# PSUM bank reallocation in the MLP phase: double-buffered mean/rstd broadcasts, two hidden-layer banks, relocated GRN sum, and earlier GRN square-root scheduling

A Trainium2 kernel in raw Bass, reviewed for correctness before it was run.

## The reference

~~~python
import numpy as np
import jax
import jax.numpy as jnp
def _softmax(x, axis=-1):
    return jax.nn.softmax(x, axis=axis)
def _gelu(x):
    return jax.nn.gelu(x, approximate=True)
def _silu(x):
    return jax.nn.silu(x)
def _sigmoid(x):
    return jax.nn.sigmoid(x)
def _layernorm(x, axis=-1, eps=1e-05):
    m = jnp.mean(x, axis=axis, keepdims=True)
    v = jnp.var(x, axis=axis, keepdims=True)
    return (x - m) / jnp.sqrt(v + eps)
def _scatter_add(tgt, idx, src, axis=0):
    return tgt.at[idx].add(src)
def _segment_sum(src, seg, n):
    return jax.ops.segment_sum(src, seg, n)
kernel_name = 'mk_conv_seq_d2_conv_nchw384_r4_2826e3'
def setup_inputs(seed: int=0):
    np.random.seed(seed)
    _w = jnp.asarray
    def _rec_inputs():
        import jax
        import jax.numpy as jnp
        _gk = jax.random.key(seed)
        x = -0.000357 + 1 * jax.random.normal(jax.random.fold_in(_gk, 1), (16, 96, 56, 56), jnp.float32)
        return x
    x = _rec_inputs()
    def _L0_conv_setup():
        import jax, jax.numpy as jnp
        import numpy as np
        DIM = 96
        HID = 4 * DIM
        EPS = 1e-06
        GRN_EPS = 1e-06
        def _block(x, dw_w, dw_b, ln_w, ln_b, w1, b1, grn_gamma, grn_beta, w2, b2):
            identity = x
            y = jax.lax.conv_general_dilated(x, dw_w, window_strides=(1, 1), padding=((3, 3), (3, 3)), dimension_numbers=('NCHW', 'OIHW', 'NCHW'), feature_group_count=DIM)
            y = y + dw_b[None, :, None, None]
            y = jnp.transpose(y, (0, 2, 3, 1))
            mu = jnp.mean(y, axis=-1, keepdims=True)
            var = jnp.mean(jnp.square(y - mu), axis=-1, keepdims=True)
            y = (y - mu) * jax.lax.rsqrt(var + EPS) * ln_w + ln_b
            y = jnp.einsum('bhwc,cd->bhwd', y, w1) + b1
            y = jax.nn.gelu(y, approximate=False)
            gx = jnp.sqrt(jnp.sum(jnp.square(y), axis=(1, 2), keepdims=True))
            nx = gx / (jnp.mean(gx, axis=-1, keepdims=True) + GRN_EPS)
            y = grn_gamma * (y * nx) + grn_beta + y
            y = jnp.einsum('bhwd,dc->bhwc', y, w2) + b2
            return identity + jnp.transpose(y, (0, 3, 1, 2))
        key = jax.random.key(seed)
        ks = jax.random.split(key, 8)
        x = jax.random.normal(ks[0], (16, DIM, 56, 56), dtype=jnp.float32)
        dw_w = jax.random.normal(ks[1], (DIM, 1, 7, 7), dtype=jnp.float32) * 0.02
        dw_b = jnp.zeros((DIM,), dtype=jnp.float32)
        ln_w = jnp.ones((DIM,), dtype=jnp.float32)
        ln_b = jnp.zeros((DIM,), dtype=jnp.float32)
        w1 = jax.random.normal(ks[2], (DIM, HID), dtype=jnp.float32) * 0.02
        b1 = jnp.zeros((HID,), dtype=jnp.float32)
        grn_gamma = jnp.zeros((HID,), dtype=jnp.float32)
        grn_beta = jnp.zeros((HID,), dtype=jnp.float32)
        w2 = jax.random.normal(ks[3], (HID, DIM), dtype=jnp.float32) * 0.02
        b2 = jnp.zeros((DIM,), dtype=jnp.float32)
        return {'x': x, 'dw_w': dw_w, 'dw_b': dw_b, 'ln_w': ln_w, 'ln_b': ln_b, 'w1': w1, 'b1': b1, 'grn_gamma': grn_gamma, 'grn_beta': grn_beta, 'w2': w2, 'b2': b2}
    _L0_conv_all = _L0_conv_setup()
    _L0_conv_in = {k: v for k, v in _L0_conv_all.items() if k in ('dw_w', 'dw_b', 'ln_w', 'ln_b', 'w1', 'b1', 'grn_gamma', 'grn_beta', 'w2', 'b2')}
    del _L0_conv_all
    def _L1_conv_setup():
        import jax, jax.numpy as jnp
        import numpy as np
        DIM = 96
        FRACTION = 16
        INTEGER = 16
        WEIGHT_BITS = 5
        SHIFT_MIN = -(2 ** (WEIGHT_BITS - 1) - 2)
        def _ste(x, qx):
            return x + jax.lax.stop_gradient(qx - x)
        def _clampabs(w, mn, mx):
            return jnp.sign(w) * jnp.clip(jnp.abs(w), mn, mx)
        def _round_power_of_2(w):
            shift = jnp.round(jnp.log2(jnp.maximum(jnp.abs(w), 1e-30)))
            return jnp.sign(w) * jnp.exp2(shift)
        def _round_to_fixed(x, fraction=FRACTION, integer=INTEGER):
            delta = 2.0 ** (-fraction)
            bound = 2.0 ** (integer - 1)
            return jnp.clip(jnp.floor(x / delta) * delta, -bound, bound - 1)
        key = jax.random.key(seed)
        k1, k2, k3 = jax.random.split(key, 3)
        x = jax.random.normal(k1, (32, DIM, 56, 56), dtype=jnp.float32)
        weight = jax.random.normal(k2, (DIM, 1, 3, 3), dtype=jnp.float32) * 0.1
        bias = jax.random.normal(k3, (DIM,), dtype=jnp.float32) * 0.01
        return {'x': x, 'weight': weight, 'bias': bias}
    _L1_conv_all = _L1_conv_setup()
    _L1_conv_in = {k: v for k, v in _L1_conv_all.items() if k in ('weight', 'bias')}
    del _L1_conv_all
    return {'x': x, 'L0_conv_dw_w': _L0_conv_in['dw_w'], 'L0_conv_dw_b': _L0_conv_in['dw_b'], 'L0_conv_ln_w': _L0_conv_in['ln_w'], 'L0_conv_ln_b': _L0_conv_in['ln_b'], 'L0_conv_w1': _L0_conv_in['w1'], 'L0_conv_b1': _L0_conv_in['b1'], 'L0_conv_grn_gamma': _L0_conv_in['grn_gamma'], 'L0_conv_grn_beta': _L0_conv_in['grn_beta'], 'L0_conv_w2': _L0_conv_in['w2'], 'L0_conv_b2': _L0_conv_in['b2'], 'L1_conv_weight': _L1_conv_in['weight'], 'L1_conv_bias': _L1_conv_in['bias']}
def reference(x, L0_conv_dw_w, L0_conv_dw_b, L0_conv_ln_w, L0_conv_ln_b, L0_conv_w1, L0_conv_b1, L0_conv_grn_gamma, L0_conv_grn_beta, L0_conv_w2, L0_conv_b2, L1_conv_weight, L1_conv_bias):
    import jax
    import jax.numpy as jnp
    def _L0_conv_ref(x, dw_w, dw_b, ln_w, ln_b, w1, b1, grn_gamma, grn_beta, w2, b2):
        import jax, jax.numpy as jnp
        import numpy as np
        DIM = 96
        HID = 4 * DIM
        EPS = 1e-06
        GRN_EPS = 1e-06
        def _block(x, dw_w, dw_b, ln_w, ln_b, w1, b1, grn_gamma, grn_beta, w2, b2):
            identity = x
            y = jax.lax.conv_general_dilated(x, dw_w, window_strides=(1, 1), padding=((3, 3), (3, 3)), dimension_numbers=('NCHW', 'OIHW', 'NCHW'), feature_group_count=DIM)
            y = y + dw_b[None, :, None, None]
            y = jnp.transpose(y, (0, 2, 3, 1))
            mu = jnp.mean(y, axis=-1, keepdims=True)
            var = jnp.mean(jnp.square(y - mu), axis=-1, keepdims=True)
            y = (y - mu) * jax.lax.rsqrt(var + EPS) * ln_w + ln_b
            y = jnp.einsum('bhwc,cd->bhwd', y, w1) + b1
            y = jax.nn.gelu(y, approximate=False)
            gx = jnp.sqrt(jnp.sum(jnp.square(y), axis=(1, 2), keepdims=True))
            nx = gx / (jnp.mean(gx, axis=-1, keepdims=True) + GRN_EPS)
            y = grn_gamma * (y * nx) + grn_beta + y
            y = jnp.einsum('bhwd,dc->bhwc', y, w2) + b2
            return identity + jnp.transpose(y, (0, 3, 1, 2))
        return _block(x, dw_w, dw_b, ln_w, ln_b, w1, b1, grn_gamma, grn_beta, w2, b2)
    def _L1_conv_ref(x, weight, bias):
        import jax, jax.numpy as jnp
        import numpy as np
        DIM = 96
        FRACTION = 16
        INTEGER = 16
        WEIGHT_BITS = 5
        SHIFT_MIN = -(2 ** (WEIGHT_BITS - 1) - 2)
        def _ste(x, qx):
            return x + jax.lax.stop_gradient(qx - x)
        def _clampabs(w, mn, mx):
            return jnp.sign(w) * jnp.clip(jnp.abs(w), mn, mx)
        def _round_power_of_2(w):
            shift = jnp.round(jnp.log2(jnp.maximum(jnp.abs(w), 1e-30)))
            return jnp.sign(w) * jnp.exp2(shift)
        def _round_to_fixed(x, fraction=FRACTION, integer=INTEGER):
            delta = 2.0 ** (-fraction)
            bound = 2.0 ** (integer - 1)
            return jnp.clip(jnp.floor(x / delta) * delta, -bound, bound - 1)
        w = _ste(weight, _clampabs(weight, 2.0 ** SHIFT_MIN, 1.0))
        w = _ste(w, _round_power_of_2(w))
        xq = _ste(x, _round_to_fixed(x))
        bq = _ste(bias, _round_to_fixed(bias))
        out = jax.lax.conv_general_dilated(xq, w, window_strides=(1, 1), padding=((1, 1), (1, 1)), feature_group_count=DIM, dimension_numbers=('NCHW', 'OIHW', 'NCHW'))
        return out + bq[None, :, None, None]
    def _gn(v, G=32, eps=1e-05):
        B_, C_, H_, W_ = v.shape
        g = v.reshape(B_, G, C_ // G, H_, W_)
        m = jnp.mean(g, axis=(2, 3, 4), keepdims=True)
        s = jnp.var(g, axis=(2, 3, 4), keepdims=True)
        return ((g - m) / jnp.sqrt(s + eps)).reshape(v.shape)
    def _ln_c(v, eps=1e-06):
        m = jnp.mean(v, axis=1, keepdims=True)
        s = jnp.var(v, axis=1, keepdims=True)
        return (v - m) / jnp.sqrt(s + eps)
    def _ln_t(v, eps=1e-05):
        m = jnp.mean(v, axis=-1, keepdims=True)
        s = jnp.var(v, axis=-1, keepdims=True)
        return (v - m) / jnp.sqrt(s + eps)
    def _to_tokens(v):
        B_, C_, H_, W_ = v.shape
        return v.reshape(B_, C_, H_ * W_).transpose(0, 2, 1)
    def _from_tokens(t, like):
        B_, C_, H_, W_ = like.shape
        return t.transpose(0, 2, 1).reshape(B_, C_, H_, W_)
    x = _L0_conv_ref(x, L0_conv_dw_w, L0_conv_dw_b, L0_conv_ln_w, L0_conv_ln_b, L0_conv_w1, L0_conv_b1, L0_conv_grn_gamma, L0_conv_grn_beta, L0_conv_w2, L0_conv_b2)
    x = _L1_conv_ref(x, L1_conv_weight, L1_conv_bias)
    return x
_drawn_inputs = setup_inputs
def setup_inputs(seed=0):
    import zlib
    import numpy as np
    out = dict(_drawn_inputs(seed))
    spreads = {'L0_conv_dw_b': (0.0, 0.318),
     'L0_conv_ln_w': (1.0, 0.6),
     'L0_conv_ln_b': (0.0, 0.8),
     'L0_conv_b1': (0.0, 0.329),
     'L0_conv_grn_gamma': (0.0, 0.8),
     'L0_conv_grn_beta': (0.0, 0.1),
     'L0_conv_b2': (0.0, 0.1)}
    factors = {}
    for name, (base, spread) in spreads.items():
        noise = np.random.default_rng([zlib.crc32(name.encode()), seed]).standard_normal(out[name].shape)
        drawn = base * np.exp(spread * noise) if base else spread * noise
        out[name] = jnp.asarray(drawn.astype(out[name].dtype))
    for name, factor in factors.items():
        out[name] = (out[name] * factor).astype(out[name].dtype)
    return out
~~~

## The kernel before

This version passed the check below.

Parts that the change does not touch are left out, as marked.

~~~python
from contextlib import ExitStack
import numpy as np
import concourse.bass as bass
from concourse import mybir
ALU = mybir.AluOpType
ACT = mybir.ActivationFunctionType
AX = mybir.AxisListType
F32 = mybir.dt.float32
F32R = mybir.dt.float32r
BF16 = mybir.dt.bfloat16
I32 = mybir.dt.int32
U32 = mybir.dt.uint32
NIMG, C, H, W = 16, 96, 56, 56
HID = 4 * C
HW = H * W
PAIR = 2 * W
NPAIR = H // 2
JP = NPAIR + 1
CB = 4
RUN = 4 * W
NRUN = H // 4
CR = CB * NRUN
CM = 2 * CR
NI2 = NIMG // 2
IG = 4
G = NIMG // IG
NBATCH = C // CB
NBODY = NBATCH // 2
HALO = 2
SLOTS = NPAIR + 2 * HALO
NPIX = NIMG * NPAIR
NCOL = NIMG * JP
LSTEP = 64
TW = 2 * LSTEP
LPAD = LSTEP
CH = 448
NCH = HW // CH
MT = HID // 128
FIX = 65536.0
LN_EPS = 1e-6
GRN_EPS = 1e-6
Z_USES = ((NCH + 1) // 2, NCH // 2)
LEAD = 2
SQ_SPLIT = 4
SQ_WIDE = SQ_SPLIT * CH
def need(eng, sem, value):
    if isinstance(value, int) and value <= 0:
        return
# ... lines 49 to 55 left out
def build(nc, x, dw_w, dw_b, ln_w, ln_b, w1, b1, grn_gamma, grn_beta, w2, b2, cw, cb, out):
    y_dram = nc.dram_tensor("y_scratch", (NIMG, C, H, W), F32)
    z_dram = nc.dram_tensor("z_scratch", (NIMG, C, H, W), F32)
    st_dram = nc.dram_tensor("stats_scratch", (6, NIMG, HW), BF16)
    lines_a = [nc.dram_tensor(f"lines_a{n}", (LPAD + C * TW * 4 + TW + LPAD,), F32) for n in range(2)]
    lines_c = [nc.dram_tensor("lines_c", (LPAD + C * TW * 2 + TW + LPAD,), F32)]
    with ExitStack() as ctx:
        def sb(name, shape, dt=F32):
            return ctx.enter_context(nc.sbuf_tensor(name, shape, dt))
        def sem(name):
            return ctx.enter_context(nc.semaphore(name))
# ... lines 67 to 93 left out
        ARENA, ARENA_R = 28672, 16384
# ... lines 95 to 143 left out
        mlp, mlp_r = Carve(arena, ARENA), Carve(arena_r, ARENA_R)
        yraw = mlp_r(C, 2, HW).bitcast(F32)
        rows = mlp_r(6, HW).bitcast(BF16).rearrange("q (s n) -> q s n", s=2)
        yh = mlp_r(C + 1, HW)
        yl = mlp_r(C + 1, HW)
        ct = mlp(C, 3, CH)
        xr = mlp(C, HW)
        hid = mlp(128, 2, MT, HW)
        vt = mlp(C, 2, CH)
        rt = mlp(C, 2, CH).bitcast(I32)
        dt_ = mlp(C, 2, CH)
        zt = mlp(C, 4, CH)
        sqd = mlp(128, SQ_WIDE // 2).bitcast(BF16)
        BANK = 512
        psum = ctx.enter_context(nc.psum_tensor("psum", [128, 8, BANK], F32))
        bank = [psum[:, i, :] for i in range(8)]
        p_in, p_conv = bank[0:2], bank[2:4]
        p_back = [psum[:, 4:6, :], psum[:, 6:8, :]]
        p_stat = [psum[:, 0:2, :], psum[:, 2:4, :]]
        p_h, p_grn, p_mean, p_rstd, p_o = bank[0:3], bank[3], bank[4], bank[5], bank[6:8]
        small_in = sem("small_in")
        consts = sem("consts")
        prep = sem("prep")
        prep_step = sem("prep_step")
        halo = sem("halo")
        lines_made = sem("lines_made")
        lines_out = sem("lines_out")
        w1_made = sem("w1_made")
        b1_mm = sem("b1_mm")
        b1_made = sem("b1_made")
        stages = {}
        for k in "ac":
            stages[k] = {n: sem(f"{k}_{n}") for n in ("x0", "x1", "t0", "t1", "tin", "xh", "xt", "conv", "yt", "back", "out", "st0", "st1")}
        wel = sem("wel")
        m2_done = sem("m2_done")
        var_ready = sem("var_ready")
        root_ready = sem("root_ready")
        ones_row = sem("ones_row")
# ... lines 182 to 188 left out
        r_in = [sem("r_in0"), sem("r_in1")]
        bc_done = sem("bc_done")
        cen_done = sem("cen_done")
        scale_done = sem("scale_done")
        yh_ready = sem("yh_ready")
        yn_ready = sem("yn_ready")
        h_done = sem("h_done")
        gelu_done = sem("gelu_done")
        sq_act = sem("sq_act")
        ss_ready = sem("ss_ready")
        gx_ready = sem("gx_ready")
        gsum_done = sem("gsum_done")
        grn_step = sem("grn_step")
        w2_ready = sem("w2_ready")
        o_done = sem("o_done")
# ... lines 204 to 215 left out
        def bodies(eng, body, peeled=1):
            for it in range(peeled):
                body(it, it == 0, False)
            with eng.Fori(peeled, NBODY - 1) as it:
                body(it, False, False)
# ... lines 221 to 234 left out
        NSMALL = 12
        block = ctx.enter_context(nc.Block())
        @block.sync
        def _(sp):
            for dst, src in ((wa, dw_w.rearrange("c o h w -> c (o h w)")),
# ... lines 240 to 249 left out
                             (b2c[:, :], b2.rearrange("(p o) -> p o", o=1))):
                sp.dma_start(dst, src, allow_slow_non_contiguous=True).then_inc(small_in, 16)
            sp.wait_ge(lines_made, 1)
            for n, (lines, made, kt) in enumerate(((lines_a[0], la_h, 4), (lines_a[1], la_l, 4), (lines_c[0], lc, 2))):
# ... lines 254 to 259 left out
            def conv_transfers(S, src, dst, lines, kt):
# ... lines 261 to 265 left out
                def body(it, first, last):
                    for s in range(2):
# ... lines 268 to 272 left out
                        for part, buf in zip(lines, (toep_h, toep_l)):
                          for r in range(2):
                            rows = bass.AP(tensor=part, offset=b * (CB * kt * TW) + LPAD + r * LSTEP - (LSTEP - 1),
                                           ap=[[1, W], [TW, CB * kt], [1, TW]])
                            sp.dma_start(buf[W * r:W * r + W, s, :, 0:kt, :].bitcast(F32), rows).then_inc(S[f"t{s}"], 16)
                        if not (isinstance(b, int) and b < 3):
                            store(b - 3, 1 - s)
# ... lines 280 to 291 left out
            def load_y(i, p):
                need(sp, scale_done, NCH * (i - 1))
                sp.dma_start(yraw[:, p, :], y_v[i]).then_inc(y_in[p], 16)
                sp.dma_start(rows[:, p, :], st_dram.ap().rearrange("q i t -> i q t")[i]).then_inc(r_in[p], 16)
            def load_x(i, t):
                need(sp, v_ready, NCH * (i - 1) + t + 1)
                sp.dma_start(xr[:, CH * t:CH * t + CH], x_v[i][:, CH * t:CH * t + CH]).then_inc(x_in[t], 16)
            def store_z(i, p, t):
                sp.wait_ge(z_ready, NCH * i + t + 1)
                sp.dma_start(z_v[i][:, CH * t:CH * t + CH], zt[:, z_slot(p, t), :]).then_inc(z_out[z_slot(p, t)], 16)
            def step(i, p, more_y=True, more_x=True):
                if more_y:
                    load_y(i + 2, p)
# ... lines 305 to 318 left out
            step(NIMG - 3, 1)
            step(NIMG - 2, 0, more_y=False)
            step(NIMG - 1, 1, more_y=False)
            step(NIMG, 0, more_y=False, more_x=False)
            for k in range(4):
                sp.wait_ge(z_out[k], 16 * Z_USES[k % 2] * NIMG // 2)
# ... lines 325 to 329 left out
        def _(pool):
            pool.memset(ident[:, :], 0.0).then_inc(prep, 1)
            pool.iota(rk[:, :].bitcast(I32), pattern=[[1, C]], base=1, channel_multiplier=0).then_inc(prep, 1)
            pool.memset(ones[:, :], 1.0).then_inc(consts, 1)
            pool.memset(pick_m[:, :], 0.0).then_inc(prep, 1)
            pool.memset(pick_r[:, :], 1.0).then_inc(prep, 1)
            pool.memset(halves[:, :], 0.5).then_inc(consts, 1)
            pool.wait_ge(prep, 4)
            pool.memset(pick_m[0:3, :], 1.0).then_inc(consts, 1)
            pool.memset(pick_r[0:3, :], 0.0).then_inc(consts, 1)
            pool.affine_select(out=ident[:, :], in_=ident[:, :], compare_op=ALU.not_equal, fill=1.0,
                               base=0, pattern=[[-1, 128]], channel_multiplier=1).then_inc(consts, 1)
            pool.wait_ge(halo, 1)
            def add(it, first, last):
                for k in range(2 * CB):
                    n = 2 * CB * it + k
                    pool.wait_ge(wel, 3 * n + 3)
                    need(pool, m2_done, n)
                    pool.tensor_tensor(m2, m2, dsq[:, k % 2, :], ALU.add).then_inc(m2_done, 1)
            bodies(pool, add)
            def low(i, p, t):
                n = NCH * i + t
                pool.wait_ge(yh_ready, n + 1)
                need(pool, h_done, MT * (n + 1 - NCH))
                pool.tensor_tensor(yl[0:C, CH * t:CH * t + CH], ct[:, 1 + (t + p) % 2, :], yh[0:C, CH * t:CH * t + CH].bitcast(F32),
                                   ALU.subtract).then_inc(yn_ready, 1)
            def step(i, p):
                fixed = isinstance(i, int)
                if not (fixed and i >= NIMG - 1):
                    for t in range(NCH):
                        low(i + 1, 1 - p, t)
                if not (fixed and i == NIMG):
                    pool.wait_ge(ss_ready, i + 1)
                    pool.tensor_tensor(gx[:, :], ss3[:, :], halves[:, :], ALU.pow).then_inc(gx_ready, 1)
            for t in range(NCH):
                low(0, 0, t)
            steps(pool, step)
        @block.tensor
        def _(pe):
            pe.wait_ge(consts, 5)
            pe.wait_ge(small_in, 16 * NSMALL)
            pe.wait_ge(w1_made, 1)
            nc.tensor.matmul(bank[6][0:C + 1, 0:HID], lnb_last, w1r[0:C], start=True, stop=True)
            for t in range(MT):
                mm = nc.tensor.matmul(bank[7][0:C, 0:1], w2r[:, t, :], bet[:, t:t + 1], start=(t == 0), stop=(t == MT - 1))
            mm.then_inc(b1_mm, 1)
            def conv_stage(S, kt, slot0, parts):
                def tin(b, s, p):
                    n = G * b + s
                    if s == 0:
                        pe.wait_ge(S[f"x{p}"], 16 * (b - p) + 32)
                    need(pe, S["xt"], n - 1)
                    for h in range(2):
                        for i in range(IG // 2):
                            at = CM * (IG // 2 * h + i)
                            mm = nc.tensor.transpose(p_in[s % 2][0:PAIR, at:at + CM],
                                                     xin[:, p, IG // 2 * s + i, PAIR * h:PAIR * h + PAIR], ident[0:CM, 0:CM])
                    mm.then_inc(S["tin"], 1)
                def convolve(b, s, p, then_back):
                    n = CB * b + s
                    if s == 0:
                        loads = 32 * (2 if toep_l in [w for w, _ in parts] else 1)
                        pe.wait_ge(S[f"t{p}"], loads // 2 * (b - p) + loads)
                        pe.wait_ge(S["xt"], G * b + G)
                    need(pe, S["yt"], n - 1)
                    todo = [(k, w, v) for k in range(kt) for w, v in parts]
                    for n, (k, w, v) in enumerate(todo):
                        if then_back and n == len(todo) - 1:
                            back_waits(b - 1, s)
                        mm = nc.tensor.matmul(p_conv[s % 2][:, 0:NCOL], w[:, p, s, k, :],
                                              v[:, p, s, slot0 + k:slot0 + k + JP, :].rearrange("p j i -> p (j i)"),
                                              start=(n == 0), stop=(n == len(todo) - 1))
                    mm.then_inc(S["conv"], 1)
                def back_waits(b, s):
                    if s == 0:
                        pe.wait_ge(S["yt"], CB * b + CB)
                    need(pe, S["out"], G * b + s - 1)
                def back(b, s, p):
                    for n in range(IG):
                        i, h = divmod(n, 2)
                        i += IG // 2 * s
                        for r in range(2):
                            q = LSTEP * (1 - r)
                            mm = nc.tensor.transpose(p_back[s % 2][0:CM, 1 - r, LSTEP * n:LSTEP * n + LSTEP],
                                                     yt[q:q + LSTEP, p, i, (h + 1 - r) % 2].rearrange("p g m -> p (g m)"),
                                                     ident[q:q + LSTEP, q:q + LSTEP])
# ... lines 416 to 418 left out
                def body(it, first, last):
                    for p in range(2):
                        b = 2 * it + p
                        for s in range(G):
                            if not (last and p == 1):
                                tin(b + 1, s, 1 - p)
                            convolve(b, s, p, not (first and p == 0))
                            if not (first and p == 0):
                                back(b - 1, s, 1 - p)
                bodies(pe, body)
                for s in range(G):
                    back_waits(NBATCH - 1, s)
                    back(NBATCH - 1, s, 1)
            pe.wait_ge(b1_made, 2)
            conv_stage(stages["a"], 4, 0, ((toep_h, xt_h), (toep_h, xt_l), (toep_l, xt_h)))
            pe.wait_ge(stages["a"]["out"], C)
            pe.wait_ge(stat_in, 1)
            for q, v in enumerate((mean_in, rstd_in)):
                for g in range(G):
                    for r in range(2):
                        a = LSTEP * (1 - r)
                        mm = nc.tensor.transpose(p_stat[q][0:IG * NPAIR, 1 - r, LSTEP * g:LSTEP * g + LSTEP],
                                                 v[a:a + LSTEP, IG * NPAIR * g:IG * NPAIR * (g + 1)], ident[a:a + LSTEP, a:a + LSTEP])
            mm.then_inc(stat_t, 1)
            pe.wait_ge(stat_split, 1)
            def bcast(i, p, t):
                if t == 0:
                    pe.wait_ge(r_in[p], 8 * (i - p) + 16)
                need(pe, scale_done, NCH * i + t)
                nc.tensor.matmul(p_mean[0:C, 0:CH], pick_m[:, :], rows[:, p, CH * t:CH * t + CH], start=True, stop=True)
                nc.tensor.matmul(p_rstd[0:C, 0:CH], pick_r[:, :], rows[:, p, CH * t:CH * t + CH], start=True, stop=True).then_inc(bc_done, 1)
            def up(i, p, t):
                pe.wait_ge(yn_ready, NCH * i + t + 1)
                for m in range(MT):
                    need(pe, gelu_done, MT * (NCH * i + t) + m + 1 - MT)
                    w, cols = slice(128 * m, 128 * m + 128), slice(CH * t, CH * t + CH)
                    nc.tensor.matmul(p_h[m][:, 0:CH], w1h[:, w], yh[:, cols], start=True, stop=False)
                    nc.tensor.matmul(p_h[m][:, 0:CH], w1h[:, w], yl[:, cols], start=False, stop=False)
                    nc.tensor.matmul(p_h[m][:, 0:CH], w1l[:, w], yh[:, cols], start=False, stop=True).then_inc(h_done, 1)
            def down(i, p, t):
                if t == 0:
                    pe.wait_ge(w2_ready, i + 1)
                need(pe, v_ready, NCH * i + t - 1)
                k = (t + p) % 2
                for m in range(MT):
                    mm = nc.tensor.matmul(p_o[k][0:C, 0:CH], w2s[:, p, m, :], hid[:, p, m, CH * t:CH * t + CH],
                                          start=(m == 0), stop=(m == MT - 1))
                mm.then_inc(o_done, 1)
            def step(i, p):
                fixed = isinstance(i, int)
                head, tail = fixed and i == 0, fixed and i == NIMG
                ahead = not (fixed and i >= NIMG - 1)
                for t in range(NCH + LEAD):
                    if head and t < NCH - 1:
                        bcast(0, 0, t + 1)
                    if t < NCH and not tail:
                        up(i, p, t)
                    if t == 0 and not head:
                        pe.wait_ge(gx_ready, i)
                        nc.tensor.matmul(p_grn[:, 0:MT], ones[:, :], gx[:, :], start=True, stop=True).then_inc(gsum_done, 1)
                    if t >= LEAD and not head:
                        down(i - 1, 1 - p, t - LEAD)
                        if ahead:
                            bcast(i + 1, 1 - p, t - LEAD)
                if head:
                    for t in range(NCH):
                        bcast(1, 1, t)
            pe.wait_ge(ones_row, 1)
            bcast(0, 0, 0)
            steps(pe, step)
            pe.wait_ge(v_ready, NCH * NIMG)
            conv_stage(stages["c"], 2, 1, ((toep_h, xt_h), (toep_h, xt_l)))
        @block.scalar
        def _(act):
            act.wait_ge(small_in, 16 * NSMALL)
            act.wait_ge(halo, 1)
            def conv_stage(S, bias, scale, rows_too):
                def xt_copy(b, s, p):
                    act.wait_ge(S["tin"], G * b + s + 1)
                    if s == 0:
                        need(act, S["conv"], CB * (b - 1))
                    for h in range(2):
                        ins = nc.scalar.activation(tile_group(xt_h, p, s, h), bank_group(s, h), ACT.Identity)
                    ins.then_inc(S["xh"], 1)
                def yt_copy(b, s, p):
                    n = CB * b + s
                    act.wait_ge(S["conv"], n + 1)
                    if s == 0:
                        need(act, S["back"], G * (b - 1))
                    if S is stages["a"]:
                        need(act, wel, 3 * (n - 2 * CB) + 1)
                    cols = p_conv[s % 2][:, 0:NCOL].rearrange("p (j i g) -> p i g j", i=NI2, g=2)
                    to = yt[:, p].rearrange("p i q g (c m) -> p q i g c m", c=CB)[:, :, :, :, s, :]
                    for part, q, shift in ((slice(0, TW), 1, 0), (slice(0, LSTEP), 0, 0), (slice(LSTEP, TW), 0, 1)):
                        j = q + 2 * shift
                        ins = nc.scalar.activation(to[part, q], cols[part, :, :, j:j + 2 * NRUN - 1:2], ACT.Identity,
                                                   bias=bias[part, bass.ds(n, 1)], scale=scale)
                    ins.then_inc(S["yt"], 1)
                def out_copy(b, s, p):
                    act.wait_ge(S["back"], G * b + s + 1)
                    if s == 0:
                        need(act, S[f"st{p}"], 16 * (b - p))
                    nc.scalar.activation(rows_group(p, s), forwards(p_back[s % 2][0:CM], IG), ACT.Identity).then_inc(S["out"], 1)
                for s in range(G):
                    xt_copy(0, s, 0)
                def body(it, first, last):
                    for p in range(2):
                        b = 2 * it + p
                        for s in range(G):
                            if not (last and p == 1):
                                xt_copy(b + 1, s, 1 - p)
                            yt_copy(b, s, p)
                            if rows_too and not (first and p == 0):
                                out_copy(b - 1, s, 1 - p)
                bodies(act, body)
                if rows_too:
                    for s in range(G):
                        out_copy(NBATCH - 1, s, 1)
            conv_stage(stages["a"], bias_a, 1.0, True)
            def squares(i, p, m, part):
                t0, t1 = ((0, SQ_SPLIT), (SQ_SPLIT, NCH))[part]
                act.wait_ge(gelu_done, MT * (NCH * i + t1 - 1) + m + 1)
                need(act, sq_act, 2 * MT * i + MT * part + m)
                nc.scalar.activation(sqd[:, 0:CH * (t1 - t0)], hid[:, p, m, CH * t0:CH * t1], ACT.Square,
                                     accum_out=ss[:, p, m, part:part + 1]).then_inc(sq_act, 1)
            act.wait_ge(var_ready, 1)
            nc.scalar.activation(root, var, ACT.Sqrt).then_inc(root_ready, 1)
            def step(i, p):
                fixed = isinstance(i, int)
                head, tail = fixed and i == 0, fixed and i == NIMG
                for t in range(NCH + LEAD):
                    if t < NCH and not tail:
                        if t == 0:
                            need(act, o_done, NCH * (i - 1))
                        for m in range(MT):
                            n = MT * (NCH * i + t) + m
                            act.wait_ge(h_done, n + 1)
                            nc.scalar.activation(hid[:, p, m, CH * t:CH * t + CH], p_h[m][:, 0:CH], ACT.Gelu).then_inc(gelu_done, 1)
                        if SQ_SPLIT <= t:
                            squares(i, p, t - SQ_SPLIT, 0)
                        if t == NCH - 1:
                            for m in range(MT):
                                squares(i, p, m, 1)
            steps(act, step)
            act.wait_ge(halo, 2)
            conv_stage(stages["c"], bias_c, -1.0 / FIX, False)
        @block.vector
        def _(dve):
            chain_sem = prep_step
            chain = [0]
            def link(ins):
                chain[0] += 1
                ins.then_inc(chain_sem, 1)
                dve.wait_ge(chain_sem, chain[0])
            def clear_halos():
                dve.memset(xt_h.rearrange("p a b c d -> p (a b c d)").bitcast(F32), 0.0)
# ... lines 575 to 584 left out
            link(dve.reciprocal(rk[:, :], ck[:, :]))
            link(dve.tensor_scalar(ck[:, :], rk[:, :], -1.0, 1.0, ALU.mult, ALU.add))
            dve.wait_ge(small_in, 16 * NSMALL)
            for dy in range(7):
# ... lines 589 to 592 left out
            link(dve.tensor_copy(la_h.bitcast(F32R), la))
            link(dve.tensor_tensor(la_l.bitcast(F32R), la, la_h, ALU.subtract))
            dve.sem_inc(lines_made, 1)
            link(dve.tensor_scalar(wc1.bitcast(U32), wc.bitcast(U32), 0x7FFFFFFF, None, ALU.bitwise_and))
# ... lines 597 to 599 left out
            link(dve.tensor_scalar(wc2, wc, 0.0, None, ALU.not_equal))
            link(dve.tensor_tensor(wc1, wc1, wc2, ALU.mult))
            link(dve.tensor_tensor(wc1, wc1, wc, ALU.subtract))
            link(dve.tensor_tensor(wc1, wc1, wc, ALU.add))
            link(dve.tensor_scalar(wc2, wc1, float(np.sqrt(2.0)), None, ALU.mult))
            link(dve.tensor_scalar(wc3.bitcast(U32), wc2.bitcast(U32), 0xFF800000, None, ALU.bitwise_and))
            link(dve.tensor_tensor(wc3, wc3, wc1, ALU.subtract))
            link(dve.tensor_tensor(wc3, wc3, wc1, ALU.add))
            for dy in range(3):
                for dx in range(3):
# ... lines 610 to 625 left out
            link(dve.tensor_copy(w1h[:, :], w1g))
            dve.tensor_tensor(w1l[:, :], w1g, w1h[:, :].bitcast(F32), ALU.subtract).then_inc(b1_made, 1)
            link(dve.tensor_tensor(cvec[:, :], bank[7][0:C, 0:1], b2c[:, :], ALU.add))
            dve.tensor_scalar(cvec[:, :], cvec[:, :], FIX, None, ALU.mult).then_inc(b1_made, 1)
            A = stages["a"]
            def runs(v):
                return v.rearrange("p (a m) -> p a m", m=NRUN)
            def low_part(S, b, s, p):
                n = G * b + s
                dve.wait_ge(S["xh"], n + 1)
                for h in range(2):
                    ins = dve.tensor_tensor(tile_group(xt_l, p, s, h), bank_group(s, h), tile_group(xt_h, p, s, h).bitcast(F32), ALU.subtract)
                ins.then_inc(S["xt"], 1)
            def conv_stage(S, update):
                for s in range(G):
                    low_part(S, 0, s, 0)
                def body(it, first, last):
                    for p in range(2):
                        b = 2 * it + p
                        for s in range(G):
                            if not (last and p == 1):
                                low_part(S, b + 1, s, 1 - p)
                            update(b, s, p)
                bodies(dve, body)
            def update(b, s, p):
                n = CB * b + s
                dve.wait_ge(A["yt"], n + 1)
                need(dve, wel, 3 * n)
                dve.tensor_tensor(runs(dev), yt[:, p].rearrange("p i q g (c m) -> p (i q g) c m", c=CB)[:, :, s], runs(mean), ALU.subtract).then_inc(wel, 1)
                dve.wait_ge(wel, 3 * n + 1)
                dve.scalar_tensor_tensor(out=mean, in0=dev, scalar=rk[:, bass.ds(n, 1)], in1=mean, op0=ALU.mult, op1=ALU.add).then_inc(wel, 1)
                need(dve, m2_done, n - 1)
                dve.scalar_tensor_tensor(out=dsq[:, s % 2, :], in0=dev, scalar=ck[:, bass.ds(n, 1)], in1=dev, op0=ALU.mult, op1=ALU.mult).then_inc(wel, 1)
            conv_stage(A, update)
            dve.wait_ge(wel, 3 * C)
            dve.wait_ge(m2_done, C)
            dve.tensor_scalar(var, m2, 1.0 / C, LN_EPS, ALU.mult, ALU.add).then_inc(var_ready, 1)
            def in_order(to, v):
                to = to.rearrange("p (i g m h) -> p h i g m", i=NI2, g=2, h=2)
# ... lines 665 to 672 left out
            link(dve.reciprocal(rstd, root))
            link(dve.tensor_tensor(dsq[:, 0, :], rstd, rstd, ALU.mult))
            link(dve.tensor_tensor(dsq[:, 0, :], dsq[:, 0, :], var, ALU.mult))
            link(dve.tensor_scalar(dsq[:, 0, :], dsq[:, 0, :], -0.5, 1.5, ALU.mult, ALU.add))
            link(dve.tensor_tensor(rstd, rstd, dsq[:, 0, :], ALU.mult))
            in_order(rstd_in, rstd).then_inc(stat_in, 1)
            dve.wait_ge(stat_t, 1)
            for q in range(2):
                v = forwards(p_stat[q][0:IG * NPAIR], G)
                link(dve.tensor_copy(res1.rearrange("p (g h w) -> p g h w", g=G, h=2), v))
                link(dve.tensor_copy(stb[:, 3 * q, :], res1))
                link(dve.tensor_tensor(res2, res1, stb[:, 3 * q, :], ALU.subtract))
                link(dve.tensor_copy(stb[:, 3 * q + 1, :], res2))
                link(dve.tensor_tensor(res1, res2, stb[:, 3 * q + 1, :], ALU.subtract))
                link(dve.tensor_copy(stb[:, 3 * q + 2, :], res1))
            dve.sem_inc(stat_split, 1)
            def centre(i, p, t):
                dve.wait_ge(bc_done, NCH * i + t + 1)
                if t == 0:
                    dve.wait_ge(y_in[p], 8 * (i - p) + 16)
                dve.tensor_tensor(ct[:, 0, :], yraw[:, p, CH * t:CH * t + CH], p_mean[0:C, 0:CH], ALU.subtract).then_inc(cen_done, 1)
            def scale(i, p, t):
                dve.wait_ge(cen_done, NCH * i + t + 1)
                need(dve, yn_ready, NCH * i + t - 1)
                dve.tensor_tensor(ct[:, 1 + (t + p) % 2, :], ct[:, 0, :], p_rstd[0:C, 0:CH], ALU.mult).then_inc(scale_done, 1)
            def high(i, p, t):
                dve.wait_ge(scale_done, NCH * i + t + 1)
                need(dve, h_done, MT * (NCH * (i - 1) + t + 1))
                dve.tensor_copy(yh[0:C, CH * t:CH * t + CH], ct[:, 1 + (t + p) % 2, :]).then_inc(yh_ready, 1)
            def normalise(i, p, t):
                for stage in (centre, scale, high):
                    stage(i, p, t)
            def grn_sums(i, p):
                dve.wait_ge(sq_act, 2 * MT * (i + 1))
                dve.tensor_reduce(ss3[:, :], ss[:, p, :, :], AX.X, ALU.add).then_inc(ss_ready, 1)
            def grn_scale(i, p):
                n = 5 * i
                dve.wait_ge(gsum_done, i + 1)
                dve.tensor_reduce(gsum[:, :], p_grn[:, 0:MT], AX.X, ALU.add).then_inc(grn_step, 1)
                dve.wait_ge(grn_step, n + 1)
                dve.tensor_scalar(gden[:, :], gsum[:, :], 1.0 / HID, GRN_EPS, ALU.mult, ALU.add).then_inc(grn_step, 1)
                dve.wait_ge(grn_step, n + 2)
                dve.reciprocal(grec[:, :], gden[:, :]).then_inc(grn_step, 1)
                dve.wait_ge(grn_step, n + 3)
                dve.scalar_tensor_tensor(out=gnx[:, :], in0=gx[:, :], scalar=grec[:, 0:1], in1=gam[:, :], op0=ALU.mult, op1=ALU.mult).then_inc(grn_step, 1)
                dve.wait_ge(grn_step, n + 4)
                dve.tensor_scalar(gsc[:, :], gnx[:, :], FIX, FIX, ALU.mult, ALU.add).then_inc(grn_step, 1)
                dve.wait_ge(grn_step, n + 5)
                for m in range(MT):
                    ins = dve.tensor_scalar(w2s[:, p, m, :], w2r[:, m, :], gsc[:, m:m + 1], None, ALU.mult)
                ins.then_inc(w2_ready, 1)
            def residual(i, p, t):
                n = NCH * i + t
                dve.wait_ge(o_done, n + 1)
                dve.wait_ge(x_in[t], 16 * i + 16)
                dve.scalar_tensor_tensor(out=vt[:, (t + p) % 2, :], in0=xr[:, CH * t:CH * t + CH], scalar=FIX,
                                         in1=p_o[(t + p) % 2][0:C, 0:CH], op0=ALU.mult, op1=ALU.add).then_inc(v_ready, 1)
            def nearest(i, p, t):
                k = (t + p) % 2
                dve.wait_ge(v_ready, NCH * i + t + 1)
                dve.tensor_scalar(rt[:, k, :], vt[:, k, :], cvec[:, 0:1], FIX * 32767.0, ALU.add, ALU.min).then_inc(r_ready, 1)
            def above(i, p, t):
                k = (t + p) % 2
                dve.wait_ge(r_ready, NCH * i + t + 1)
                dve.scalar_tensor_tensor(out=dt_[:, k, :], in0=vt[:, k, :], scalar=cvec[:, 0:1], in1=rt[:, k, :],
                                         op0=ALU.add, op1=ALU.subtract).then_inc(d_ready, 1)
            def floor_of(i, p, t):
                k = (t + p) % 2
                dve.wait_ge(d_ready, NCH * i + t + 1)
                need(dve, z_out[z_slot(p, t)], 8 * Z_USES[t % 2] * (i - p) + 16 * (t // 2))
                dve.scalar_tensor_tensor(out=zt[:, z_slot(p, t), :], in0=dt_[:, k, :], scalar=0.0, in1=rt[:, k, :],
                                         op0=ALU.is_lt, op1=ALU.subtract).then_inc(z_ready, 1)
            def step(i, p):
                fixed = isinstance(i, int)
                head, tail = fixed and i == 0, fixed and i == NIMG
                ahead = not (fixed and i >= NIMG - 1)
                if head:
                    for t in range(1, NCH):
                        normalise(0, 0, t)
                    for t in range(NCH):
                        normalise(1, 1, t)
                    grn_sums(i, p)
                    return
                grn_scale(i - 1, 1 - p)
                if not (fixed and i == 1):
                    for stage in (residual, nearest, above, floor_of):
                        stage(i - 2, p, NCH - 1)
                for t in range(NCH):
                    if t == NCH - 1 and not tail:
                        grn_sums(i, p)
                    for norm, rnd in ((centre, residual), (scale, nearest), (high, above), (None, floor_of)):
                        if norm and ahead:
                            norm(i + 1, 1 - p, t)
                        if t > 0:
                            rnd(i - 1, 1 - p, t - 1)
                if tail:
                    for stage in (residual, nearest, above, floor_of):
                        stage(i - 1, 1 - p, NCH - 1)
            dve.memset(yh[C:C + 1, :].bitcast(F32), 1.0)
            dve.memset(yl[C:C + 1, :].bitcast(F32), 0.0).then_inc(ones_row, 1)
            normalise(0, 0, 0)
            steps(dve, step)
            dve.wait_ge(z_ready, NCH * NIMG)
            for k in range(4):
                dve.wait_ge(z_out[k], 16 * Z_USES[k % 2] * NIMG // 2)
            dve.wait_ge(sq_act, 2 * MT * NIMG)
            link(clear_halos())
            dve.sem_inc(halo, 1)
            S = stages["c"]
            def out_copy(b, s, p):
                dve.wait_ge(S["back"], G * b + s + 1)
                if s == 0:
                    need(dve, S[f"st{p}"], 16 * (b - p))
                dve.tensor_copy(rows_group(p, s), forwards(p_back[s % 2][0:CM], IG)).then_inc(S["out"], 1)
            def last_batch(b, s, p):
                if not (isinstance(b, int) and b == 0):
                    out_copy(b - 1, s, 1 - p)
            conv_stage(S, last_batch)
            for s in range(G):
                out_copy(NBATCH - 1, s, 1)
_INS = ["x", "L0_conv_dw_w", "L0_conv_dw_b", "L0_conv_ln_w", "L0_conv_ln_b", "L0_conv_w1", "L0_conv_b1",
        "L0_conv_grn_gamma", "L0_conv_grn_beta", "L0_conv_w2", "L0_conv_b2", "L1_conv_weight", "L1_conv_bias"]
def kernel(**inputs):
# ... lines 796 to 798 left out
    from concourse.bass_utils import run_bass_kernel_spmd as _run
    nc = _bacc.Bacc("TRN2", target_bir_lowering=False, num_devices=1)
    arrays, args = {}, []
    for name in _INS:
        a = _np.ascontiguousarray(inputs[name])
        arrays[f"in_{name}_dram"] = a
        args.append(nc.dram_tensor(f"in_{name}_dram", a.shape, _mybir.dt.from_np(a.dtype), kind="ExternalInput").ap())
    args.append(nc.dram_tensor("out_0_dram", (NIMG, C, H, W), F32, kind="ExternalOutput").ap())
# ... lines 807 to 810 left out
~~~

## The change

The MLP phase gives the mean and rstd broadcasts two PSUM banks each, so the tensor engine can broadcast the next chunk while the vector engine still reads the current one. To free the banks, the up-projection rotates over two banks instead of three. The three-column GRN sum moves into the unused tail columns of the second output bank. The GRN square root, and for image 0 also the GRN sum of squares, are issued one chunk earlier, and broadcasts go ahead of down-projections, to shorten the stall at each image boundary.

~~~diff
--- before.py
+++ after.py
@@ -159,9 +159,10 @@
         bank = [psum[:, i, :] for i in range(8)]
         p_in, p_conv = bank[0:2], bank[2:4]
         p_back = [psum[:, 4:6, :], psum[:, 6:8, :]]
         p_stat = [psum[:, 0:2, :], psum[:, 2:4, :]]
-        p_h, p_grn, p_mean, p_rstd, p_o = bank[0:3], bank[3], bank[4], bank[5], bank[6:8]
+        p_h, p_mean, p_rstd, p_o = bank[0:2], bank[2:4], bank[4:6], bank[6:8]
+        p_grn = bank[7][:, CH:CH + MT]
         small_in = sem("small_in")
         consts = sem("consts")
         prep = sem("prep")
         prep_step = sem("prep_step")
@@ -354,14 +355,14 @@
                 pool.tensor_tensor(yl[0:C, CH * t:CH * t + CH], ct[:, 1 + (t + p) % 2, :], yh[0:C, CH * t:CH * t + CH].bitcast(F32),
                                    ALU.subtract).then_inc(yn_ready, 1)
             def step(i, p):
                 fixed = isinstance(i, int)
-                if not (fixed and i >= NIMG - 1):
-                    for t in range(NCH):
+                for t in range(NCH):
+                    if t == NCH - 1 and not (fixed and i == NIMG):
+                        pool.wait_ge(ss_ready, i + 1)
+                        pool.tensor_tensor(gx[:, :], ss3[:, :], halves[:, :], ALU.pow).then_inc(gx_ready, 1)
+                    if not (fixed and i >= NIMG - 1):
                         low(i + 1, 1 - p, t)
-                if not (fixed and i == NIMG):
-                    pool.wait_ge(ss_ready, i + 1)
-                    pool.tensor_tensor(gx[:, :], ss3[:, :], halves[:, :], ALU.pow).then_inc(gx_ready, 1)
             for t in range(NCH):
                 low(0, 0, t)
             steps(pool, step)
         @block.tensor
@@ -443,19 +444,20 @@
             pe.wait_ge(stat_split, 1)
             def bcast(i, p, t):
                 if t == 0:
                     pe.wait_ge(r_in[p], 8 * (i - p) + 16)
-                need(pe, scale_done, NCH * i + t)
-                nc.tensor.matmul(p_mean[0:C, 0:CH], pick_m[:, :], rows[:, p, CH * t:CH * t + CH], start=True, stop=True)
-                nc.tensor.matmul(p_rstd[0:C, 0:CH], pick_r[:, :], rows[:, p, CH * t:CH * t + CH], start=True, stop=True).then_inc(bc_done, 1)
+                need(pe, scale_done, NCH * i + t - 1)
+                k = (t + p) % 2
+                nc.tensor.matmul(p_mean[k][0:C, 0:CH], pick_m[:, :], rows[:, p, CH * t:CH * t + CH], start=True, stop=True)
+                nc.tensor.matmul(p_rstd[k][0:C, 0:CH], pick_r[:, :], rows[:, p, CH * t:CH * t + CH], start=True, stop=True).then_inc(bc_done, 1)
             def up(i, p, t):
                 pe.wait_ge(yn_ready, NCH * i + t + 1)
                 for m in range(MT):
-                    need(pe, gelu_done, MT * (NCH * i + t) + m + 1 - MT)
+                    need(pe, gelu_done, MT * (NCH * i + t) + m - 1)
                     w, cols = slice(128 * m, 128 * m + 128), slice(CH * t, CH * t + CH)
-                    nc.tensor.matmul(p_h[m][:, 0:CH], w1h[:, w], yh[:, cols], start=True, stop=False)
-                    nc.tensor.matmul(p_h[m][:, 0:CH], w1h[:, w], yl[:, cols], start=False, stop=False)
-                    nc.tensor.matmul(p_h[m][:, 0:CH], w1l[:, w], yh[:, cols], start=False, stop=True).then_inc(h_done, 1)
+                    nc.tensor.matmul(p_h[(p + t + m) % 2][:, 0:CH], w1h[:, w], yh[:, cols], start=True, stop=False)
+                    nc.tensor.matmul(p_h[(p + t + m) % 2][:, 0:CH], w1h[:, w], yl[:, cols], start=False, stop=False)
+                    nc.tensor.matmul(p_h[(p + t + m) % 2][:, 0:CH], w1l[:, w], yh[:, cols], start=False, stop=True).then_inc(h_done, 1)
             def down(i, p, t):
                 if t == 0:
                     pe.wait_ge(w2_ready, i + 1)
                 need(pe, v_ready, NCH * i + t - 1)
@@ -474,13 +476,13 @@
                     if t < NCH and not tail:
                         up(i, p, t)
                     if t == 0 and not head:
                         pe.wait_ge(gx_ready, i)
-                        nc.tensor.matmul(p_grn[:, 0:MT], ones[:, :], gx[:, :], start=True, stop=True).then_inc(gsum_done, 1)
+                        nc.tensor.matmul(p_grn, ones[:, :], gx[:, :], start=True, stop=True).then_inc(gsum_done, 1)
                     if t >= LEAD and not head:
-                        down(i - 1, 1 - p, t - LEAD)
                         if ahead:
                             bcast(i + 1, 1 - p, t - LEAD)
+                        down(i - 1, 1 - p, t - LEAD)
                 if head:
                     for t in range(NCH):
                         bcast(1, 1, t)
             pe.wait_ge(ones_row, 1)
@@ -552,9 +554,9 @@
                             need(act, o_done, NCH * (i - 1))
                         for m in range(MT):
                             n = MT * (NCH * i + t) + m
                             act.wait_ge(h_done, n + 1)
-                            nc.scalar.activation(hid[:, p, m, CH * t:CH * t + CH], p_h[m][:, 0:CH], ACT.Gelu).then_inc(gelu_done, 1)
+                            nc.scalar.activation(hid[:, p, m, CH * t:CH * t + CH], p_h[(p + t + m) % 2][:, 0:CH], ACT.Gelu).then_inc(gelu_done, 1)
                         if SQ_SPLIT <= t:
                             squares(i, p, t - SQ_SPLIT, 0)
                         if t == NCH - 1:
                             for m in range(MT):
@@ -689,13 +691,13 @@
             def centre(i, p, t):
                 dve.wait_ge(bc_done, NCH * i + t + 1)
                 if t == 0:
                     dve.wait_ge(y_in[p], 8 * (i - p) + 16)
-                dve.tensor_tensor(ct[:, 0, :], yraw[:, p, CH * t:CH * t + CH], p_mean[0:C, 0:CH], ALU.subtract).then_inc(cen_done, 1)
+                dve.tensor_tensor(ct[:, 0, :], yraw[:, p, CH * t:CH * t + CH], p_mean[(t + p) % 2][0:C, 0:CH], ALU.subtract).then_inc(cen_done, 1)
             def scale(i, p, t):
                 dve.wait_ge(cen_done, NCH * i + t + 1)
                 need(dve, yn_ready, NCH * i + t - 1)
-                dve.tensor_tensor(ct[:, 1 + (t + p) % 2, :], ct[:, 0, :], p_rstd[0:C, 0:CH], ALU.mult).then_inc(scale_done, 1)
+                dve.tensor_tensor(ct[:, 1 + (t + p) % 2, :], ct[:, 0, :], p_rstd[(t + p) % 2][0:C, 0:CH], ALU.mult).then_inc(scale_done, 1)
             def high(i, p, t):
                 dve.wait_ge(scale_done, NCH * i + t + 1)
                 need(dve, h_done, MT * (NCH * (i - 1) + t + 1))
                 dve.tensor_copy(yh[0:C, CH * t:CH * t + CH], ct[:, 1 + (t + p) % 2, :]).then_inc(yh_ready, 1)
@@ -707,9 +709,9 @@
                 dve.tensor_reduce(ss3[:, :], ss[:, p, :, :], AX.X, ALU.add).then_inc(ss_ready, 1)
             def grn_scale(i, p):
                 n = 5 * i
                 dve.wait_ge(gsum_done, i + 1)
-                dve.tensor_reduce(gsum[:, :], p_grn[:, 0:MT], AX.X, ALU.add).then_inc(grn_step, 1)
+                dve.tensor_reduce(gsum[:, :], p_grn, AX.X, ALU.add).then_inc(grn_step, 1)
                 dve.wait_ge(grn_step, n + 1)
                 dve.tensor_scalar(gden[:, :], gsum[:, :], 1.0 / HID, GRN_EPS, ALU.mult, ALU.add).then_inc(grn_step, 1)
                 dve.wait_ge(grn_step, n + 2)
                 dve.reciprocal(grec[:, :], gden[:, :]).then_inc(grn_step, 1)
@@ -749,10 +751,11 @@
                 if head:
                     for t in range(1, NCH):
                         normalise(0, 0, t)
                     for t in range(NCH):
+                        if t == NCH - 1:
+                            grn_sums(i, p)
                         normalise(1, 1, t)
-                    grn_sums(i, p)
                     return
                 grn_scale(i - 1, 1 - p)
                 if not (fixed and i == 1):
                     for stage in (residual, nearest, above, floor_of):
~~~

## The check

The check is the build for the chip, then a run in the instruction-level simulator with its race detector on. The run must end, and the outputs must be finite and agree with the reference within bounds. The ways it can end:

A. it passes
B. a data race: two accesses to the same memory (SBUF, PSUM or DRAM) that nothing orders, a PSUM bank conflict among them
C. a semaphore race: a wait that different increments can meet, or an increment or clear that is not ordered with a wait and can change what the wait sees
D. deadlock or hang: instructions wait on each other for ever, whether the build finds the cycle, the simulator stops, or the run times out
E. NaN or inf turns up in an output or on the way
F. wrong values: finite, but they differ from the reference by more than the check allows
G. a read of memory that was never written or still holds another tile's data, or an access out of bounds
H. the build refuses the kernel: no space, an operand or instruction that the hardware rules do not allow, or a check of the builder such as low-precision accumulation
I. the chip stops the program with an error

## The review, before the run

Constants: NCH = 7, MT = 3, LEAD = 2, and p is the parity of image i.

**p_h, two banks: safe.** With n = 21i + 3t + m, the parity of n is (p+t+m)%2, which is the index used on both PE and ACT. `need(pe, gelu_done, MT * (NCH * i + t) + m - 1)` waits for n-1 gelus, so gelu n-2, the last reader of that bank, is done.

**p_mean / p_rstd, two banks each: safe.** Chunk n = 7i+t has parity (t+p)%2. `need(pe, scale_done, NCH * i + t - 1)` means scale n-2 is done, and centre n-2 precedes it. The single `ct[:, 0, :]` lost its protection through PE. However, `high` waits on `scale_done` for n+1 before centre n+1 issues, so it stays ordered.

**Phase boundaries: safe.** PE waits on `out`, `stat_split` and `b1_made` before the MLP phase, and on `v_ready` 112 before stage c.

**gx and ss3: safe.** grn_scale(i-1) finishes on DVE before grn_sums(i), and pow(i) waits for `ss_ready`.

**Deadlock: none found.**
- Pool blocks at t = 6 before low(i+1,6). DVE reaches grn_sums(i) needing only lows up to (i+1,3).
- scale(i+1,6) needs low(i+1,4), which is already issued.
- At PE t = 8, bcast(i+1,6) needs only scale(i+1,4).
- In the head, grn_sums(0) needs only the ups of image 0, which precede every bcast(1,·) on PE.

**Written bits: safe.** The GRN matmul uses `start=True` in bank 7, but no down group is open then, because PE runs each group whole. Only bits are cleared, so p_o data waiting in columns 0:448 survives.

**p_grn in bank 7: least trusted.** `p_grn = bank[7][:, CH:CH + MT]` shares a bank with p_o[1]. The columns are disjoint, but the matmul writes 128 partitions and `residual` reads 0:96 of the same bank. The Trainium skill's "PSUM — Partial Sum Buffer" page says a PE write against a DVE read of one bank and quadrant collides even at disjoint columns. The two must therefore be ordered by bank.

GRN matmul i runs in PE step(i), after down(i-2,6), up(i,0) and `pe.wait_ge(gx_ready, i)`. The residuals of image i-2 order against it as follows:
- Chunk 6: DVE waits for `gsum_done` in grn_scale(i-1) first. Ordered.
- Chunk 4: down(i-2,6) needs `v_ready` 7(i-2)+5, so residual 4 is done. Ordered.
- Chunk 5: that count stops at residual 4, so no `v_ready` wait covers it. For even i its bank index is (5+0)%2 = 1, which is bank 7.

The remaining route is `gx_ready`. Pool's pow(i-1) now runs before low(i,6), so it implies only high(i,5) and `ss_ready`. DVE signals `ss_ready` in grn_sums(i-1), at the top of t = 6 in step(i-1). centre(i,6) and then residual(i-2,5) come after it. up(i,0) waits only on `yn_ready` 7i+1 and on gelus, neither of which follows residual(i-2,5).

The old Pool order would have closed this gap. Pow came after low(i,6) while norms ran ahead, and low(i,6) needs high(i,6), which follows residual(i-2,5). Hoisting pow and sharing the bank together remove the edge.

The first instance is i = 2: the GRN matmul against residual(0,0,5), with nothing between them. The overlap is real at i = 16. DVE step(15) has no norms, so residual(14,5) follows grn_sums(15) directly. PE step(16) has no up, so the matmul needs only a tiny pow after the same grn_sums. A 448-column PSUM read takes over half a microsecond, so the matmul should land inside it.

For odd i, chunk 5 sits in bank 6 and there is no conflict.

**Reverse direction: safe.** down(i-1,0) waits for `w2_ready` i, so grn_scale has finished reading p_grn before any down writes bank 7 again.

**Values and build: safe.** The bytes are disjoint and the arithmetic is unchanged. Columns 448:451 fit the 512-column bank.

Chances: A 8%, B 85%, C 1%, D 2%, E 0.5%, F 1%, G 1%, H 0.5%, I 1%.

Forecast: B

## The result

The version failed with a data race.

~~~text
PsumBankConflict: PSUM bank conflict (core 0): PE WRITE(psum) and the earlier DVE READ(psum) both use PSUM bank 7, partitions 0-31, and nothing orders them: the earlier instruction is DVE instruction #697 and engine PE is only synchronized with DVE instructions through #695. Two engines may not access one 2048-byte PSUM bank within the same 32-partition quadrant at the same time, reads included and whether or not their bytes overlap (here partitions 0-95 on DVE and 0-127 on PE): the bank is one single-ported RAM per partition and the hardware does not arbitrate. On trn2 the NEFF runs to completion and NRT reports TRAINIUM_NC_ERROR_TYPE_PSUM_COLLISION (NRT_EXEC_COMPLETED_WITH_ERR, code 1004), a colliding read can return corrupted data and a colliding Activation or DVE write is mostly dropped; measured for every pairing of a PE write, an Activation read or write and a DVE read or write in one block, clean across quadrants and across banks. Order the two with a semaphore wait, or put them on different banks. (neuron-cc's scheduler fences such pairs, in a pass concourse does not run; Tile serializes the accesses to each PSUM bank.)
Prior Instruction I-5570 : DVE TensorScalarPtr wait:S[x_in5]>=16 out=[dt.float32@arena_set+23744:[[28672, 96], [1, 448]]] in=[dt.float32@arena_set+3584:[[28672, 96], [1, 448]], 65536, dt.float32@psum_set+3584:[[4096, 96], [1, 448]]] op0=AluOpType.mult reverse0=False op1=AluOpType.add reverse1=False apply_transpose=False is_tensor_scalar_addr=False is_scalar_tensor_tensor=True is_tensor_tensor_scan=False negate_second_output=False  update:S[v_ready]++1
Current Instruction I-2235 :  PE Matmult wait:S[gx_ready]>=2 out=[dt.float32@psum_set+4032:[[4096, 128], [1, 3]]] in=[dt.float32@gx_set:[[3, 128], [1, 3]], dt.float32@ones_set:[[128, 128], [1, 128]]] start_tensor_calc=True stop_tensor_calc=True tile_size=(128, 128) tile_position=(0, 0)  update:S[gsum_done]++1
~~~

## The repair

A later version passed the same check. Against the failing version:

~~~diff
--- before.py
+++ after.py
@@ -155,19 +155,19 @@
         zt = mlp(C, 4, CH)
         sqd = mlp(128, SQ_WIDE // 2).bitcast(BF16)
         BANK = 512
         psum = ctx.enter_context(nc.psum_tensor("psum", [128, 8, BANK], F32))
         bank = [psum[:, i, :] for i in range(8)]
         p_in, p_conv = bank[0:2], bank[2:4]
         p_back = [psum[:, 4:6, :], psum[:, 6:8, :]]
         p_stat = [psum[:, 0:2, :], psum[:, 2:4, :]]
         p_h, p_mean, p_rstd, p_o = bank[0:2], bank[2:4], bank[4:6], bank[6:8]
-        p_grn = bank[7][:, CH:CH + MT]
+        p_grn = [b[:, CH:CH + MT] for b in p_o]
         small_in = sem("small_in")
         consts = sem("consts")
         prep = sem("prep")
         prep_step = sem("prep_step")
         halo = sem("halo")
         lines_made = sem("lines_made")
         lines_out = sem("lines_out")
         w1_made = sem("w1_made")
         b1_mm = sem("b1_mm")
@@ -471,19 +471,20 @@
                 head, tail = fixed and i == 0, fixed and i == NIMG
                 ahead = not (fixed and i >= NIMG - 1)
                 for t in range(NCH + LEAD):
                     if head and t < NCH - 1:
                         bcast(0, 0, t + 1)
                     if t < NCH and not tail:
                         up(i, p, t)
                     if t == 0 and not head:
                         pe.wait_ge(gx_ready, i)
-                        nc.tensor.matmul(p_grn, ones[:, :], gx[:, :], start=True, stop=True).then_inc(gsum_done, 1)
+                        need(pe, v_ready, NCH * (i - 1) - 1)
+                        nc.tensor.matmul(p_grn[1 - p], ones[:, :], gx[:, :], start=True, stop=True).then_inc(gsum_done, 1)
                     if t >= LEAD and not head:
                         if ahead:
                             bcast(i + 1, 1 - p, t - LEAD)
                         down(i - 1, 1 - p, t - LEAD)
                 if head:
                     for t in range(NCH):
                         bcast(1, 1, t)
             pe.wait_ge(ones_row, 1)
             bcast(0, 0, 0)
@@ -704,19 +705,19 @@
             def normalise(i, p, t):
                 for stage in (centre, scale, high):
                     stage(i, p, t)
             def grn_sums(i, p):
                 dve.wait_ge(sq_act, 2 * MT * (i + 1))
                 dve.tensor_reduce(ss3[:, :], ss[:, p, :, :], AX.X, ALU.add).then_inc(ss_ready, 1)
             def grn_scale(i, p):
                 n = 5 * i
                 dve.wait_ge(gsum_done, i + 1)
-                dve.tensor_reduce(gsum[:, :], p_grn, AX.X, ALU.add).then_inc(grn_step, 1)
+                dve.tensor_reduce(gsum[:, :], p_grn[p], AX.X, ALU.add).then_inc(grn_step, 1)
                 dve.wait_ge(grn_step, n + 1)
                 dve.tensor_scalar(gden[:, :], gsum[:, :], 1.0 / HID, GRN_EPS, ALU.mult, ALU.add).then_inc(grn_step, 1)
                 dve.wait_ge(grn_step, n + 2)
                 dve.reciprocal(grec[:, :], gden[:, :]).then_inc(grn_step, 1)
                 dve.wait_ge(grn_step, n + 3)
                 dve.scalar_tensor_tensor(out=gnx[:, :], in0=gx[:, :], scalar=grec[:, 0:1], in1=gam[:, :], op0=ALU.mult, op1=ALU.mult).then_inc(grn_step, 1)
                 dve.wait_ge(grn_step, n + 4)
                 dve.tensor_scalar(gsc[:, :], gnx[:, :], FIX, FIX, ALU.mult, ALU.add).then_inc(grn_step, 1)
                 dve.wait_ge(grn_step, n + 5)
~~~

## Which parts matter

Each of these was run through the same check:

- only the part of the repair at lines 480 to 480 (from `nc.tensor.matmul(p_grn, ones[:, :], gx[:, :], start=True, stop=True).t`) of the failing version: was refused by the build ("AssertionError: matmul output partition dimension mismatch: expected 128 (lhsT free dimension), but got 3 /   line 368, in build: @block.tensor /   line 491, in _: steps(pe, step)")
- only the part of the repair at lines 713 to 713 (from `dve.tensor_reduce(gsum[:, :], p_grn, AX.X, ALU.add).then_inc(grn_step,`) of the failing version: was refused by the build ("AssertionError: tensor_reduce partition size mismatch: AP[0] has 128 partitions, AP[1] has 3 partitions /   line 777, in _: steps(dve, step) /   line 225, in steps: step(1, 1)")
- the repair without its part at lines 164 to 164 (from `p_grn = bank[7][:, CH:CH + MT]`) of the failing version: was refused by the build ("AssertionError: matmul output partition dimension mismatch: expected 128 (lhsT free dimension), but got 3 /   line 368, in build: @block.tensor /   line 491, in _: steps(pe, step)")

## Why

**Which two instructions.** The PE instruction waits for `gx_ready` >= 2 and writes 3 columns over 128 partitions at psum offset 4032, which is 7·512 + 448. That is the GRN matmul on `p_grn = bank[7][:, CH:CH + MT]` at i = 2, placed by `pe.wait_ge(gx_ready, i)`. The DVE instruction waits for `x_in5` >= 16, multiplies by 65536, increments `v_ready` and reads 448 columns at offset 3584, which is bank 7. That is `residual(0, 0, 5)`: `16 * i + 16` is 16 for i = 0, and `(t + p) % 2` is 1 for t = 5, p = 0. The bytes are disjoint, but the bank is the same.

**Why nothing orders them.** DVE runs `step(1, 1)`. At t = 6 it issues `grn_sums(1)`, then centre(2, 0, 6), then residual(0, 0, 5). `grn_sums(1)` increments `ss_ready`, Pool computes `gx` and increments `gx_ready`, and PE may issue its matmul.

That chain reaches only as far as `grn_sums(1)`. The numbers fit: with the residual at #697, centre would be #696 and the reduce #695, and PE is synchronized through #695.

PE's other waits do not help:
- In down(0, 0, 6), `need(pe, v_ready, NCH * i + t - 1)` asks for 5, which is residuals 0 to 4.
- up(2, 0, 0) asks only for low(2, 0, 0) and for earlier gelus.

**What in the change caused it.** Before, `p_grn` was bank 3, which no residual reads. Moving it into bank 7 gave that bank a second PE writer without the wait that `down` uses.

The Pool change matters too. The old order ran pow(1) after low(2, 0, 6), which needs high(2, 0, 6), and that follows residual(0, 0, 5) on DVE. With the old order this pair would, by reading, have been ordered. At i = 16 it would not, because Pool's step 15 issues no `low`. Restoring the Pool order would therefore not be a full repair by reading (not run).

**What removes it.** The repair adds `need(pe, v_ready, NCH * (i - 1) - 1)` before the matmul. At i = 2 the value is 6, which counts residuals 0 to 5 of image 0. In general it covers residual(i-2, 5), the same value that down(i-1, 0) waits for later. At i = 1 it is -1 and `need` skips it. The increment comes from the reading instruction itself, so this is a real order, and the repaired version passed.

It cannot wait on itself by reading: residual(i-2, 5) stands in DVE's step i-1, before grn_scale(i-1), which waits for this matmul.

**The alternating bank.** `p_grn = [b[:, CH:CH + MT] for b in p_o]`, `p_grn[1 - p]` and `p_grn[p]` move the GRN columns between banks 6 and 7. By reading, they do not remove this conflict. At i = 2 the index is 1, bank 7 again. At odd i it is bank 6, where chunk 5 of the odd image i-2 also lies. Without the wait, alternation would expose odd i as well (not run).

With a fixed bank 7, the wait alone appears, by reading, to order these accesses. At odd i, chunk 6 of image i-2 is in bank 7, but DVE reads it only after grn_scale(i-1) has waited for `gsum_done`. Chunk 4 is covered by the wait of `down`. This smaller repair was not run.

**What the runs of parts decide.** All three were refused by the build, because an index meant for a list was applied to a [128, 3] access pattern. They show that the indexed uses do not build without the list definition. They do not separate the wait from the alternation.

**Unrelated lines.** The two-bank rotation of `p_h`, `p_mean` and `p_rstd` is not touched by the repair. The head reordering of `grn_sums` has no residual beside it.

## On a chip

It can do harm: the tool message and the Trainium skill's "PSUM — Partial Sum Buffer" page say that a PE write and a DVE read in one bank and quadrant at the same time raise a collision error (status 1004), can corrupt the read, and are not held apart by hardware even at disjoint columns. The corrupted read would be the residual's up to 448 output columns. Whether the two accesses overlap in time on a chip is not shown, since the checker reports a missing order rather than a measured overlap.

## The review in hindsight

The review was right, in letter, place and first instance. The deciding step was treating `p_grn` and `p_o[1]` as one resource despite disjoint columns, then listing the residual chunks one by one against PE's waits. Chunk 4 is covered by the `v_ready` wait of `down` and chunk 6 by `gsum_done`. For chunk 5 it found that "that count stops at residual 4, so no `v_ready` wait covers it". Following `gx_ready` back to `grn_sums`, ahead of residual(i-2, 5) in DVE order, gave the pair the tool named at i = 2.

One statement is too broad if read alone: "The old Pool order would have closed this gap." That holds only where Pool has a low(i, 6); the review's next sentence limits it with "while norms ran ahead" but does not draw the consequence. At i = 16, which the review picked as its strongest case of overlap, Pool's step 15 issues no `low`, so the old order would have left the pair open there. A reader who took the sentence at face value might restore the Pool order and keep a race at the last image.

The claim that "The overlap is real at i = 16" is an estimate of timing that the run does not confirm; the run reported the conflict at i = 2.

## What to carry to other kernels

When a small result moves into the spare columns of a PSUM bank already in use, treat it as a new writer of the whole bank in every quadrant it touches. Check what orders it against each access of another engine to that bank, earlier and later, chunk by chunk by bank parity.

A semaphore chain says nothing about instructions that stand after its increment in the producer's program order. When a change moves an instruction earlier, list the accesses that its old place ordered by accident, including at the peeled first and last trips, where the helping instructions may be absent.
